# Sine token embedding, gated scan, SwiGLU and segment-interpolated GELU feed-forward layer

A Trainium2 kernel in raw Bass, and a series of changes to it. Each change is traced through the code, then its result is given.

Tokens are processed in chunks of 512, and the program is software-pipelined. Iteration i handles embedding, first norm, gated scan and second norm of chunk i, SwiGLU, third norm and the first feed-forward product of chunk i - 1, and the feed-forward finish and store of chunk i - 2. Matmuls and transposes run on the tensor engine into eight PSUM banks: four rotating `mmb`, two `trb` for transposes and two `rowb` for row results. The scalar engine evaluates activations and makes the high halves of split operands, the vector engine does statistics, scans, low halves and interpolation, gpsimd does small elementwise work and the low halves of three weights, and the sync engine issues the loads and stores. Within the iterations, apart from waits on setup work, every cross-engine order rests on a counting semaphore with a fixed number of increments per chunk, which `wait` turns into a threshold.

## The inputs

The reference program's inputs, by name, type and shape:

~~~text
x: int32 [4, 1024]
L0_tok_w1: float32 [64, 16]
L0_tok_b1: float32 [64]
L0_tok_w2: float32 [64, 64]
L0_tok_b2: float32 [64]
L0_tok_w3: float32 [64, 64]
L0_tok_b3: float32 [64]
L0_tok_wo: float32 [256, 64]
L0_tok_bo: float32 [256]
L0_tok_impulse_scale: float32 []
L0_attn_rms_mix_w: float32 [256]
L0_attn_rms_ffn_w: float32 [256]
L0_attn_Wg: float32 [256, 256]
L0_attn_bg: float32 [256]
L0_attn_Wv: float32 [256, 256]
L0_attn_bv: float32 [256]
L0_attn_Wd: float32 [256, 256]
L0_attn_bd: float32 [256]
L0_attn_W_gate: float32 [768, 256]
L0_attn_W_up: float32 [768, 256]
L0_attn_W_out: float32 [256, 768]
L0_ffn_w1: float32 [256, 1024]
L0_ffn_b1: float32 [1024]
L0_ffn_w2: float32 [1024, 256]
L0_ffn_b2: float32 [256]
~~~

## The kernel

This version passes the check below.

~~~python
from contextlib import ExitStack
import concourse.bass as bass
from concourse import mybir
F32 = mybir.dt.float32
F32R = mybir.dt.float32r
I32 = mybir.dt.int32
I16 = mybir.dt.int16
ALU = mybir.AluOpType
ACT = mybir.ActivationFunctionType
P = 128
CH = 512
NT = CH // P
BITS = 16
HID = 64
D = 256
KD = D // P
TWO_PI = 6.283185
TURNS = 30.0 / 6.283185307179586
ROUND = 12582912.0
QUANT = 256.0
SEG = 64
LN_EPS, RMS_EPS = 1e-5, 1e-6
RA = 3
RG = 3
RM = 2
def tower(nc, ids, ids_rows, w1, w2, w3, wo, bo, impulse, vectors, w_gvd, w_gu, w_out, f_w1, f_w2, f_b2,
          out):
    NTOK = ids.shape[0]
    NCH = NTOK // CH
    NPAIR = NCH // 2
    FS = w_out.shape[0] // P
    FF = f_w2.shape[0] // P
    NG = 3 * KD
    assert NCH % 2 == 0 and NCH >= 6
    with ExitStack() as ctx:
        def sb(name, shape, dt=F32):
            return ctx.enter_context(nc.sbuf_tensor(name, shape, dt))
        def sem(name):
            return ctx.enter_context(nc.semaphore(name))
        arena = sb("arena", [P, 18432])
        place = {}
        used = 0
        for name, size in (("h", 1024), ("x", 1024), ("x2", 1024), ("xn", 1024), ("x3", 512),
                           ("h3", 2048), ("gvd", 3072), ("seg", 512), ("th", 1024),
                           ("mag", 2048), ("pos", 2048), ("grid", 3072)):
            place[name] = arena[:, used:used + size]
            used += size
        rows = lambda v: v.rearrange("p (t d) -> p t d", d=D)
        h = rows(place["h"])
        x = rows(place["x"])
        x2 = rows(place["x2"])
        xn = rows(place["xn"])
        x3 = place["x3"]
        h3 = place["h3"].rearrange("p (b t d) -> p b t d", b=2, d=D)
        gvd = place["gvd"].rearrange("p (g k n) -> p g k n", g=3, k=KD)
        gate_t, val_t, dec_t = gvd[:, 0], gvd[:, 1], gvd[:, 2]
        seg = place["seg"].bitcast(I16).rearrange("p (b n) -> p b n", b=RM)
        th = place["th"].rearrange("p (b n) -> p b n", b=2)
        mag = place["mag"].bitcast(I16).rearrange("p (b n) -> p b n", n=CH)
        pos = place["pos"].bitcast(I16).rearrange("p (b n) -> p b n", n=CH)
        grid = place["grid"].rearrange("p (b e n) -> p b e n", b=RG, e=2)
        st_gvd = place["gvd"][:, 0:1536]
        st_gu = place["grid"]
        st_out = arena[:, 9728:9728 + 1536]
        st_w1 = place["mag"]
        st_w2 = place["pos"]
        assert used == 18432 and 512 + 4096 + 2048 + 3072 == 9728
        bits_i = arena[0:2 * BITS, 0:2048].bitcast(I32)
        bits_f = arena[0:2 * BITS, 0:2048].rearrange("p (j n) -> p j n", n=CH)
        sines = arena[:, 2048:4096].rearrange("p (j n) -> p j n", n=CH)
        turns = place["h3"].rearrange("p (j n) -> p j n", n=CH)
        whole = place["gvd"][:, 1536:2560].rearrange("p (b n) -> p b n", n=CH)
        wt1, wt2, wt3 = (place["gvd"][:, 2560 + n * P:2560 + (n + 1) * P] for n in range(3))
        wt1 = wt1[0:2 * BITS]
        sines3 = sb("sines3", [P, NPAIR, CH])
        xt = [sb(f"xt_{s}", [P, KD, CH], F32R) for s in ("a_hi", "a_lo", "b_hi", "b_lo")]
        xta, xtb = xt[0:2], xt[2:4]
        sw_hi = sb("sw_hi", [P, RA, CH], F32R)
        sw_lo = sb("sw_lo", [P, RA, CH], F32R)
        ffn = sb("ffn", [P, FF, CH], F32R)
        def pair(name, blocks, width):
            return [sb(f"{name}_{s}", [P, blocks, width], F32R) for s in ("hi", "lo")]
        wgvd, wgu, wout = pair("wgvd", KD, 3 * D), pair("wgu", KD, 2 * FS * P), pair("wout", FS, D)
        wf1, wf2 = pair("wf1", KD, FF * P), pair("wf2", FF, D)
        wemb = sb("wemb", [P, D])
        b2t = sb("b2t", [P, D])
        ident = sb("ident", [P, P])
        vecs = sb("vecs", [P, 3 + 5 * KD + FF])
        bias_t = vecs[:, 0:3]
        norm_w = vecs[:, 3:3 + 2 * KD].rearrange("p (n k) -> p n k", n=2)
        gvd_b = vecs[:, 3 + 2 * KD:3 + 5 * KD].rearrange("p (g k) -> p g k", g=3)
        f1_b = vecs[:, 3 + 5 * KD:]
        ids_r = place["gvd"][:, 2944:2944 + NCH * NT].bitcast(I32)
        imp = sb("imp", [P, 1])
        act_s = sb("act_s", [P, NCH * NT])
        shift = sb("shift", [2 * BITS, 1], I32)
        ones_i = sb("ones_i", [2 * BITS, 1], I32)
        bitmask = sb("bitmask", [2 * BITS, 1], I32)
        expo = sb("expo", [P, 8])
        quarter = sb("quarter", [P, 1])
        st = sb("st", [P, NT, 6])
        mv = sb("mv", [P, NT, 2])
        st3 = sb("st3", [P, NT, 6])
        mv3 = sb("mv3", [P, NT, 2])
        nmean = sb("nmean", [P, NT])
        pin = sb("pin", [P, 2 * NT])
        scales = sb("scales", [P, 2 * NT])
        ss = sb("ss", [P, NT])
        pin2 = sb("pin2", [P, NT])
        r2 = sb("r2", [P, NT])
        pin3 = sb("pin3", [P, NT])
        rstd3 = sb("rstd3", [P, NT])
        carry = sb("carry", [P, KD])
        bank = [ctx.enter_context(nc.psum_tensor(f"bank{n}", [P, CH], F32)) for n in range(8)]
        mmb = bank[0:4]
        trb = bank[4:6]
        rowb = bank[6:8]
        loads = {n: sem(f"load_{n}") for n in ("tok", "small", "gvd", "gu", "out", "w1", "w2")}
        s_const = sem("const_ready")
        s_mask = sem("mask_ready")
        s_bits = sem("bits_ready")
        s_tok_mm = sem("tok_mm")
        s_tok_t = sem("tok_turns")
        s_tok_k = sem("tok_whole")
        s_tok_r = sem("tok_reduced")
        s_tok_y = sem("tok_sine")
        s_whi = sem("weights_hi")
        s_wsc = sem("weights_scaled")
        s_wlo_v = sem("weights_lo_vector")
        s_wlo_p = sem("weights_lo_pool")
        K = {}
        def stage(name, per_chunk):
            s = sem(name)
            K[name] = per_chunk
            return (s, per_chunk)
        emb_mm, t1_mm, gvd_mm, t2_mm, t3_mm = (stage(n, k) for n, k in (
            ("emb_mm", 2), ("t1_mm", KD), ("gvd_mm", NG), ("t2_mm", 2), ("t3_mm", KD)))
        gu_mm, out_mm, t4_mm, f1_mm, f2_mm = (stage(n, k) for n, k in (
            ("gu_mm", 2 * FS), ("out_mm", FS), ("t4_mm", KD), ("f1_mm", FF), ("f2_mm", 2)))
        x3_rdy, h_rdy, t1_hi, gvd_th, sq_rdy, t3_hi = (stage(n, k) for n, k in (
            ("x3_rdy", 1), ("h_rdy", 1), ("t1_hi", KD), ("gvd_th", NG), ("sq_rdy", 1),
            ("t3_hi", KD)))
        th_rdy, sw_hi_rdy, t4_hi, mag_rdy, pos_rdy, grid_rdy = (stage(n, k) for n, k in (
            ("th_rdy", FS), ("sw_hi_rdy", FS), ("t4_hi", KD), ("mag_rdy", FF), ("pos_rdy", FF),
            ("grid_rdy", FF)))
        st_rdy, mv_rdy, xn_rdy, t1_lo, xs_rdy, scan_rdy = (stage(n, k) for n, k in (
            ("st_rdy", 1), ("mv_rdy", 1), ("xn_rdy", 1), ("t1_lo", KD), ("xs_rdy", KD),
            ("scan_rdy", KD)))
        x2_rdy, xn2_rdy, t3_lo, sg_rdy, sw_rdy, sw_lo_rdy = (stage(n, k) for n, k in (
            ("x2_rdy", 2), ("xn2_rdy", 1), ("t3_lo", KD), ("sg_rdy", FS), ("sw_rdy", FS),
            ("sw_lo_rdy", FS)))
        h3_rdy, st3_rdy, mv3_rdy, xn3_rdy, t4_lo = (stage(n, k) for n, k in (
            ("h3_rdy", 2), ("st3_rdy", 1), ("mv3_rdy", 1), ("xn3_rdy", 1), ("t4_lo", KD)))
        seg_rdy, prod_rdy, interp_rdy, gelu_rdy, q_rdy, y_rdy = (stage(n, k) for n, k in (
            ("seg_rdy", FF), ("prod_rdy", FF), ("interp_rdy", FF), ("gelu_rdy", FF),
            ("q_rdy", 2), ("y_rdy", 2)))
        carry_rdy = stage("carry_rdy", 1)
        ln1_step, ln1_rdy, x_rdy, dec_rdy, r2_step, r2_rdy, hx_rdy = (stage(n, k) for n, k in (
            ("ln1_step", 1), ("ln1_rdy", 1), ("x_rdy", 1), ("dec_rdy", KD), ("r2_step", 1),
            ("r2_rdy", 1), ("hx_rdy", 1)))
        ln3_step, ln3_rdy, diff_rdy, ffn_rdy = (stage(n, k) for n, k in (
            ("ln3_step", 1), ("ln3_rdy", 1), ("diff_rdy", FF), ("ffn_rdy", FF)))
        stored = stage("stored", 16)
        def wait(eng, what, c, n, behind=0):
            s, per = what
            value = (c - behind) * per + n
            if isinstance(c, int):
                if value > 0:
                    eng.wait_ge(s, value)
            else:
                eng.wait_ge(s, value)
        def apart(eng):
            eng.nop(nofuse=True)
        GU0, GVD0, FF20, FF10 = 0, 2 * FS, 2 * FS + NG, 2 * FS + NG + 2
        USES = FF10 + FF
        assert USES % len(mmb) == 0
        def bank_free(eng, i, first, use):
            use, back = use - len(mmb), 0
            if use < 0:
                use, back = use + USES, 1
            j = i if isinstance(i, int) else first
            while True:
                if j - back < 0:
                    return
                if use < GVD0:
                    offset = 1
                elif use < FF20:
                    offset = 0
                elif use < FF10:
                    offset = 2
                else:
                    offset = 1
                if 0 <= j - back - offset < NCH:
                    break
                use -= len(mmb)
                if use < 0:
                    use, back = use + USES, back + 1
            c = i - back - offset
            if use < GVD0:
                wait(eng, sw_rdy if use % 2 else sg_rdy, c, use // 2 + 1)
            elif use < FF20:
                wait(eng, gvd_th, c, use - GVD0 + 1)
            elif use < FF10:
                wait(eng, y_rdy, c, use - FF20 + 1)
            else:
                wait(eng, pos_rdy, c, use - FF10 + 1)
        def iterations(eng, body):
            body(0, 0, 0)
            between_first(eng)
            body(1, 1, 0)
            with eng.Fori(0, NPAIR - 1) as r:
                body(2 * r + 2, 2, r + 1)
                body(2 * r + 3, 3, r + 1)
            body(NCH, NCH, NPAIR)
            body(NCH + 1, NCH + 1, NPAIR)
        def between_first(eng):
            late[eng]()
        late = {}
        def active(first, looped_offset):
            return 0 <= first - looped_offset < NCH
        block = ctx.enter_context(nc.Block())
        @block.sync
        def _(sp):
            tok, small = loads["tok"], loads["small"]
            by_pair = ids.rearrange("(j g n) -> g j n", g=2, n=CH)
            for g in range(2):
                dst = bits_i[g * BITS:(g + 1) * BITS, :].rearrange("p (j n) -> p j n", n=CH)
                sp.dma_start(dst, by_pair[g].partition_broadcast(BITS)).then_inc(tok, 16)
            sp.wait_ge(s_const, 3)
            for g in range(2):
                c0, c1 = g * HID, (g + 1) * HID
                sp.dma_start(wt1[g * BITS:(g + 1) * BITS, c0:c1], w1).then_inc(tok, 16)
                sp.dma_start(wt2[c0:c1, c0:c1], w2).then_inc(tok, 16)
                sp.dma_start(wt3[c0:c1, c0:c1], w3).then_inc(tok, 16)
            sp.dma_start(vecs[:], vectors).then_inc(tok, 16)
            sp.dma_start(ids_r, ids_rows).then_inc(small, 16)
            sp.dma_start(imp[:], impulse.partition_broadcast(P)).then_inc(small, 16)
            sp.dma_start(b2t[:], f_b2.partition_broadcast(P)).then_inc(stored[0], 16)
            sp.dma_start(wemb[0:HID, :], wo).then_inc(small, 16)
            sp.dma_start(wemb[HID:HID + 1, :], bo.rearrange("(o d) -> o d", o=1)).then_inc(small, 16)
            for name, dst, src in (("gvd", st_gvd, w_gvd), ("gu", st_gu, w_gu), ("out", st_out, w_out),
                                   ("w1", st_w1, f_w1), ("w2", st_w2, f_w2)):
                src = src.rearrange("(k p) n -> p k n", p=P)
                sp.dma_start(dst.rearrange("p (k n) -> p k n", k=src.shape[1]), src).then_inc(loads[name], 16)
            o = out.rearrange("(c t p) d -> c p t d", t=NT, p=P)
            def body(i, first, pair_):
                if active(first, 2):
                    wait(sp, y_rdy, i - 2, 2)
                    sp.dma_start(o[i - 2], h3[:, first % 2]).then_inc(stored[0], 16)
            late[sp] = lambda: None
            iterations(sp, body)
            sp.wait_ge(stored[0], 16 * (NCH + 1))
        NTOKLOAD, NSMALL = 16 * (2 + 2 * 3 + 1), 16 * 4
        @block.gpsimd
        def _(pool):
            nc.gpsimd.memset(wt1[:], 0.0).then_inc(s_const, 1)
            nc.gpsimd.memset(wt2[:], 0.0).then_inc(s_const, 1)
            nc.gpsimd.memset(wt3[:], 0.0).then_inc(s_const, 1)
            nc.gpsimd.iota(shift[:], pattern=[[0, 1]], base=0, channel_multiplier=1).then_inc(s_const, 1)
            nc.gpsimd.memset(ones_i[:], 1).then_inc(s_const, 1)
            nc.gpsimd.memset(ident[:], 0.0).then_inc(s_const, 1)
            pool.wait_ge(s_const, 6)
            nc.gpsimd.affine_select(out=ident[:], in_=ident[:], compare_op=ALU.not_equal, fill=1.0, base=0,
                                    pattern=[[-1, P]], channel_multiplier=1).then_inc(s_const, 1)
            nc.gpsimd.memset(expo[:], -0.5).then_inc(s_const, 1)
            nc.gpsimd.memset(quarter[:], -0.25).then_inc(s_const, 1)
            pool.wait_ge(s_const, 9)
            nc.gpsimd.memset(x3[HID:HID + 1, :], 1.0).then_inc(s_const, 1)
            def setup_late():
                n = 0
                for name, stg, (hi, lo), scale, order in (("out", st_out, wout, 0.5, 0), ("w1", st_w1, wf1, QUANT, 1),
                                                          ("w2", st_w2, wf2, None, 2)):
                    flat = lambda v: v[:].rearrange("p k n -> p (k n)")
                    pool.wait_ge(s_whi, 3 + order)
                    if scale is not None:
                        nc.gpsimd.tensor_scalar(stg, stg, scale, 0.0, ALU.mult, ALU.add).then_inc(s_wsc, 1)
                        n += 1
                        pool.wait_ge(s_wsc, n)
                    nc.gpsimd.tensor_tensor(flat(lo), stg, flat(hi).bitcast(F32), ALU.subtract).then_inc(s_wlo_p, 1)
            late[pool] = setup_late
            def gelu_slot(c, k):
                if k + 1 < FF:
                    b = k + 1
                    wait(pool, grid_rdy, c, b + 1)
                    g = grid[:, b % RG]
                    nc.gpsimd.tensor_tensor(g[:, 1], g[:, 1], g[:, 0], ALU.subtract).then_inc(diff_rdy[0], 1)
                if k >= 0:
                    wait(pool, gelu_rdy, c, k + 1)
                    apart(pool)
                    nc.gpsimd.tensor_scalar(ffn[:, k], pos[:, k], 1.0, 0.0, ALU.mult, ALU.add).then_inc(ffn_rdy[0], 1)
            def body(i, first, pair_):
                if active(first, 0):
                    wait(pool, mv_rdy, i, 1)
                    apart(pool)
                    nc.gpsimd.tensor_scalar(nmean[:], mv[:, :, 0], -1.0, 0.0, ALU.mult, ALU.add)
                    nc.gpsimd.tensor_scalar(pin[:, 0:NT], mv[:, :, 1], 1.0, LN_EPS, ALU.mult, ALU.add)
                    nc.gpsimd.tensor_scalar(pin[:, NT:], mv[:, :, 1], 1.0 + RMS_EPS, RMS_EPS * LN_EPS, ALU.mult,
                                            ALU.add).then_inc(ln1_step[0], 1)
                    wait(pool, ln1_step, i, 1)
                    nc.gpsimd.tensor_tensor(scales[:], pin[:], expo[:, 0:2 * NT], ALU.pow).then_inc(ln1_rdy[0], 1)
                if active(first, 2):
                    gelu_slot(i - 2, 1)
                    gelu_slot(i - 2, 2)
                if active(first, 0):
                    wait(pool, ln1_rdy, i, 1)
                    wait(pool, h_rdy, i, 1)
                    wait(pool, x2_rdy, i, 2, behind=1)
                    apart(pool)
                    for t in range(NT):
                        ins = nc.gpsimd.tensor_scalar(x[:, t], h[:, t], nmean[:, t:t + 1], scales[:, t:t + 1],
                                                      ALU.add, ALU.mult)
                    ins.then_inc(x_rdy[0], 1)
                if active(first, 2):
                    for k in range(3, FF):
                        gelu_slot(i - 2, k)
                if active(first, 1):
                    wait(pool, mv3_rdy, i - 1, 1)
                    apart(pool)
                    nc.gpsimd.tensor_scalar(pin3[:], mv3[:, :, 1], 1.0, LN_EPS, ALU.mult, ALU.add).then_inc(ln3_step[0], 1)
                    wait(pool, ln3_step, i - 1, 1)
                    nc.gpsimd.tensor_tensor(rstd3[:], pin3[:], expo[:, 0:NT], ALU.pow).then_inc(ln3_rdy[0], 1)
                if active(first, 0):
                    for k in range(KD):
                        wait(pool, gvd_th, i, 3 * k + 3)
                        apart(pool)
                        nc.gpsimd.tensor_scalar(dec_t[:, k], dec_t[:, k], 0.499, 0.5, ALU.mult,
                                                ALU.add).then_inc(dec_rdy[0], 1)
                if active(first, 1):
                    gelu_slot(i - 1, -1)
                if active(first, 0):
                    wait(pool, sq_rdy, i, 1)
                    apart(pool)
                    nc.gpsimd.tensor_scalar(pin2[:], ss[:], 1.0 / D, RMS_EPS, ALU.mult, ALU.add).then_inc(r2_step[0], 1)
                    wait(pool, r2_step, i, 1)
                    nc.gpsimd.tensor_tensor(r2[:], pin2[:], expo[:, 0:NT], ALU.pow).then_inc(r2_rdy[0], 1)
                if active(first, 1):
                    gelu_slot(i - 1, 0)
                if active(first, 0):
                    wait(pool, xn2_rdy, i, 1)
                    nc.gpsimd.tensor_tensor(place["x2"], place["x2"], place["h"], ALU.add).then_inc(hx_rdy[0], 1)
            iterations(pool, body)
        @block.tensor
        def _(pe):
            pe.wait_ge(loads["tok"], NTOKLOAD)
            for layer, w in enumerate((wt1, wt2, wt3)):
                for j in range(NPAIR):
                    if layer == 0:
                        pe.wait_ge(s_bits, 1)
                        src = bits_f[:, j]
                    else:
                        pe.wait_ge(s_tok_y, (layer - 1) * NPAIR + j + 1)
                        pe.wait_ge(s_tok_t, (layer - 1) * NPAIR + j + 1)
                        src = sines[:, j]
                    pe.matmul(mmb[j][:], w[:], src, start=True, stop=True).then_inc(s_tok_mm, 1)
            def embed(c):
                wait(pe, x3_rdy, c, 1)
                for t in range(NT):
                    mm = pe.matmul(rowb[t // 2][:, t % 2 * D:(t % 2 + 1) * D], x3[0:HID + 1, t * P:(t + 1) * P],
                                   wemb[0:HID + 1, :], start=True, stop=True)
                    if t % 2:
                        mm.then_inc(emb_mm[0], 1)
            def to_columns(src, done):
                for k in range(KD):
                    for t in range(NT):
                        mm = pe.transpose(trb[k][:, t * P:(t + 1) * P], src[:, t, k * P:(k + 1) * P], ident[:])
                    mm.then_inc(done[0], 1)
            def product(dst, w, cols, xs):
                terms = [(w[a][:, k, cols], xs[b][:, k]) for k in range(KD) for a, b in ((0, 0), (1, 0), (0, 1))]
                for n, (lhs, rhs) in enumerate(terms):
                    mm = pe.matmul(dst, lhs, rhs, start=n == 0, stop=n == len(terms) - 1)
                return mm
            def gate_up(i, first, f):
                for e in range(2):
                    use = GU0 + 2 * f + e
                    bank_free(pe, i, first, use)
                    n = e * FS + f
                    product(mmb[use % 4][:], wgu, slice(n * P, (n + 1) * P), xta).then_inc(gu_mm[0], 1)
            def swiglu_out(c, f):
                wait(pe, sw_hi_rdy, c, f + 1)
                wait(pe, sw_lo_rdy, c, f + 1)
                a = f % RA
                for t in range(NT):
                    dst = rowb[t // 2][:, t % 2 * D:(t % 2 + 1) * D]
                    rows_ = slice(t * P, (t + 1) * P)
                    for n, (lhs, rhs) in enumerate(((sw_hi, wout[0]), (sw_hi, wout[1]), (sw_lo, wout[0]))):
                        mm = pe.matmul(dst, lhs[:, a, rows_], rhs[:, f, :], start=f == 0 and n == 0 and t % 2 == 0,
                                       stop=f == FS - 1 and n == 2 and t % 2 == 1, skip_group_check=True)
                mm.then_inc(out_mm[0], 1)
            def body(i, first, pair_):
                if active(first, 0):
                    if first == 0:
                        pe.wait_ge(loads["small"], NSMALL)
                        pe.wait_ge(s_const, 10)
                    wait(pe, h3_rdy, i - 1, 2, behind=1)
                    embed(i)
                if active(first, 1):
                    c = i - 1
                    wait(pe, t3_hi, c, KD)
                    wait(pe, t3_lo, c, KD)
                    if first == 1:
                        pe.wait_ge(s_whi, 2)
                        pe.wait_ge(s_wlo_v, 2 * KD)
                    for f in range(FS):
                        gate_up(i, first, f)
                        if f == 2:
                            if first == 1:
                                pe.wait_ge(s_wlo_p, 1)
                            if active(first, 0):
                                wait(pe, h_rdy, i, 1)
                            else:
                                wait(pe, h3_rdy, c - 1, 2)
                        if f >= 2:
                            swiglu_out(c, f - 2)
                    swiglu_out(c, FS - 2)
                if active(first, 0):
                    wait(pe, xn_rdy, i, 1)
                    to_columns(xn, t1_mm)
                if active(first, 1):
                    swiglu_out(i - 1, FS - 1)
                if active(first, 0):
                    if first == 0:
                        pe.wait_ge(s_whi, 1)
                        pe.wait_ge(s_wlo_v, KD)
                    wait(pe, t1_hi, i, KD)
                    wait(pe, t1_lo, i, KD)
                    for n in range(NG):
                        use = GVD0 + n
                        bank_free(pe, i, first, use)
                        col = (n % 3 * KD + n // 3) * P
                        product(mmb[use % 4][:], wgvd, slice(col, col + P), xta).then_inc(gvd_mm[0], 1)
                if active(first, 2):
                    c = i - 2
                    wait(pe, ffn_rdy, c, FF)
                    for t in range(NT):
                        use = FF20 + t // 2
                        if t % 2 == 0:
                            bank_free(pe, i, first, use)
                        for b in range(FF):
                            for e in range(2):
                                mm = pe.matmul(mmb[use % 4][:, t % 2 * D:(t % 2 + 1) * D], ffn[:, b, t * P:(t + 1) * P],
                                               wf2[e][:, b, :], start=b == 0 and e == 0, stop=b == FF - 1 and e == 1)
                        if t % 2:
                            mm.then_inc(f2_mm[0], 1)
                if active(first, 1):
                    wait(pe, xn3_rdy, i - 1, 1)
                    to_columns(xn, t4_mm)
                    wait(pe, t4_hi, i - 1, KD)
                    wait(pe, t4_lo, i - 1, KD)
                    if first == 1:
                        pe.wait_ge(s_wlo_p, 3)
                for b in range(FF):
                    if active(first, 1):
                        use = FF10 + b
                        bank_free(pe, i, first, use)
                        product(mmb[use % 4][:], wf1, slice(b * P, (b + 1) * P), xtb).then_inc(f1_mm[0], 1)
                    if b == 0 and active(first, 0):
                        wait(pe, scan_rdy, i, KD)
                        for half in range(2):
                            for t in (2 * half, 2 * half + 1):
                                for k in range(KD):
                                    mm = pe.transpose(trb[half][:, (t % 2 * KD + k) * P:(t % 2 * KD + k + 1) * P],
                                                      gate_t[:, k, t * P:(t + 1) * P], ident[:])
                            mm.then_inc(t2_mm[0], 1)
                if active(first, 0):
                    wait(pe, xn2_rdy, i, 1)
                    to_columns(xn, t3_mm)
            late[pe] = lambda: None
            iterations(pe, body)
        @block.scalar
        def _(act):
            for layer in range(3):
                for j in range(NPAIR):
                    act.wait_ge(s_tok_r, layer * NPAIR + j + 1)
                    dst = sines3[:, j] if layer == 2 else sines[:, j]
                    if layer == 1:
                        act.wait_ge(s_tok_mm, NPAIR + j + 1)
                    nc.scalar.activation(dst, turns[:, j], ACT.Sin, scale=TWO_PI).then_inc(s_tok_y, 1)
                if layer == 0:
                    act.wait_ge(loads["small"], NSMALL)
                    act.wait_ge(loads["gvd"], 16)
                    for k in range(KD):
                        ins = nc.scalar.activation(wgvd[0][:, k], st_gvd.rearrange("p (k n) -> p k n", k=KD)[:, k], ACT.Copy,
                                                   scale=norm_w[:, 0, k:k + 1])
                    ins.then_inc(s_whi, 1)
            act.wait_ge(loads["gu"], 16)
            for k in range(KD):
                ins = nc.scalar.activation(wgu[0][:, k], st_gu.rearrange("p (k n) -> p k n", k=KD)[:, k], ACT.Copy,
                                           scale=norm_w[:, 1, k:k + 1])
            ins.then_inc(s_whi, 1)
            def setup_late():
                for name, stg, w, scale in (("out", st_out, wout, 0.5), ("w1", st_w1, wf1, QUANT), ("w2", st_w2, wf2, 1.0)):
                    act.wait_ge(loads[name], 16)
                    nc.scalar.activation(w[0][:].rearrange("p k n -> p (k n)"), stg, ACT.Copy, scale=scale).then_inc(s_whi, 1)
            late[act] = setup_late
            def take_sines(c, parity, pair_):
                wait(act, emb_mm, c, 2, behind=1)
                half = slice(parity * HID, (parity + 1) * HID)
                src = sines3[half, pair_] if isinstance(pair_, int) else sines3[half, bass.ds(pair_, 1), :].rearrange("p o n -> p (o n)")
                nc.scalar.activation(x3[0:HID, :], src, ACT.Copy).then_inc(x3_rdy[0], 1)
            def hi_parts(c, mm, dst, done):
                for k in range(KD):
                    wait(act, mm, c, k + 1)
                    nc.scalar.activation(dst[0][:, k], trb[k][:], ACT.Copy).then_inc(done[0], 1)
            def grid_values(c, b):
                wait(act, seg_rdy, c, b + 1)
                wait(act, gelu_rdy, c, b - RG + 1)
                g = grid[:, b % RG]
                nc.scalar.activation(g[:, 0], seg[:, b % RM], ACT.Gelu, scale=-1.0 / QUANT)
                nc.scalar.activation(g[:, 1], seg[:, b % RM], ACT.Gelu, scale=-1.0 / QUANT,
                                     bias=quarter[:]).then_inc(grid_rdy[0], 1)
            act.wait_ge(s_tok_y, 3 * NPAIR)
            take_sines(0, 0, 0)
            act.wait_ge(s_mask, 6)
            def body(i, first, pair_):
                parity = first % 2
                if active(first, 0):
                    wait(act, hx_rdy, i, 1, behind=1)
                    for t in range(NT):
                        if t % 2 == 0:
                            wait(act, emb_mm, i, t // 2 + 1)
                        if isinstance(i, int):
                            s = act_s[:, NT * i + t:NT * i + t + 1]
                        else:
                            s = act_s[:, bass.ds(NT * i + t, 1)]
                        ins = nc.scalar.activation(h[:, t], rowb[t // 2][:, t % 2 * D:(t % 2 + 1) * D], ACT.Copy, scale=s)
                    ins.then_inc(h_rdy[0], 1)
                if active(first, 1):
                    c = i - 1
                    if first == 1:
                        act.wait_ge(s_wlo_p, 3)
                        act.wait_ge(s_wlo_v, 2 * KD)
                    for f in range(FS + 1):
                        if f < FS:
                            wait(act, gu_mm, c, 2 * f + 1)
                            wait(act, sw_lo_rdy, c, f - 1)
                            nc.scalar.activation(th[:, f % 2], mmb[(GU0 + 2 * f) % 4][:], ACT.Tanh,
                                                 scale=0.5).then_inc(th_rdy[0], 1)
                        if f >= 1:
                            wait(act, sw_rdy, c, f)
                            wait(act, out_mm, c, f - RA)
                            nc.scalar.activation(sw_hi[:, (f - 1) % RA], th[:, (f - 1) % 2], ACT.Copy).then_inc(sw_hi_rdy[0], 1)
                        if active(first, 2) and 1 + f + 2 < FF:
                            grid_values(i - 2, 1 + f + 2)
                elif active(first, 2):
                    for b in range(3, FF):
                        grid_values(i - 2, b)
                if active(first, 0):
                    hi_parts(i, t1_mm, xta, t1_hi)
                    wait(act, t2_mm, i, 2, behind=1)
                    for n in range(NG):
                        g, k = n % 3, n // 3
                        wait(act, gvd_mm, i, n + 1)
                        nc.scalar.activation(gvd[:, g, k], mmb[(GVD0 + n) % 4][:], ACT.Tanh, bias=gvd_b[:, g, k:k + 1],
                                             scale=1.0 if g == 1 else 0.5).then_inc(gvd_th[0], 1)
                if active(first, 1):
                    hi_parts(i - 1, t4_mm, xtb, t4_hi)
                for b in range(FF):
                    if active(first, 1):
                        c = i - 1
                        src = mmb[(FF10 + b) % 4][:]
                        wait(act, f1_mm, c, b + 1)
                        nc.scalar.activation(mag[:, b], src, ACT.Abs, bias=f1_b[:, b:b + 1]).then_inc(mag_rdy[0], 1)
                        nc.scalar.activation(pos[:, b], src, ACT.Relu, bias=f1_b[:, b:b + 1]).then_inc(pos_rdy[0], 1)
                        if b in (1, 3, 5):
                            grid_values(c, b // 2)
                    if b == 3 and active(first, 0):
                        wait(act, x2_rdy, i, 2)
                        for t in range(NT):
                            ins = nc.scalar.activation(trb[t // 2][:, t % 2 * D:(t % 2 + 1) * D], x2[:, t], ACT.Square,
                                                       accum_out=ss[:, t:t + 1])
                        ins.then_inc(sq_rdy[0], 1)
                if active(first, 0):
                    take_sines(i + 1, 1 - parity, pair_ if parity == 0 else (pair_ + 1) % NPAIR)
                if active(first, 0):
                    hi_parts(i, t3_mm, xta, t3_hi)
            iterations(act, body)
        @block.vector
        def _(dve):
            V = nc.vector
            dve.wait_ge(s_const, 5)
            V.tensor_scalar(shift[:], shift[:], BITS - 1, None, ALU.bitwise_and).then_inc(s_mask, 1)
            dve.wait_ge(s_mask, 1)
            V.tensor_tensor(bitmask[:], ones_i[:], shift[:], ALU.logical_shift_left).then_inc(s_mask, 1)
            dve.wait_ge(loads["tok"], NTOKLOAD)
            dve.wait_ge(s_mask, 2)
            V.tensor_tensor(bits_i, bits_i, bitmask[:].broadcast_to([2 * BITS, NPAIR * CH]), ALU.bitwise_and).then_inc(s_mask, 1)
            dve.wait_ge(s_mask, 3)
            V.tensor_scalar(arena[0:2 * BITS, 0:2048], bits_i, 0.0, 0.5, ALU.is_gt, ALU.subtract).then_inc(s_bits, 1)
            V.tensor_scalar(bias_t, bias_t, TURNS, None, ALU.mult).then_inc(s_bits, 1)
            dve.wait_ge(s_bits, 2)
            def split_lo(stg, w, n):
                v = stg.rearrange("p (k n) -> p k n", k=KD)
                for k in range(KD):
                    V.scalar_tensor_tensor(out=w[1][:, k], in0=v[:, k], scalar=norm_w[:, n, k:k + 1],
                                           in1=w[0][:, k].bitcast(F32), op0=ALU.mult, op1=ALU.subtract).then_inc(s_wlo_v, 1)
            for layer in range(3):
                for j in range(NPAIR):
                    n = layer * NPAIR + j
                    scale = 2 * TURNS if layer == 0 else TURNS
                    dve.wait_ge(s_tok_mm, n + 1)
                    if layer:
                        dve.wait_ge(s_tok_y, n - NPAIR + 1)
                    V.tensor_scalar(turns[:, j], mmb[j][:], scale, bias_t[:, layer:layer + 1], ALU.mult,
                                    ALU.add).then_inc(s_tok_t, 1)
                    dve.wait_ge(s_tok_t, n + 1)
                    V.tensor_scalar(whole[:, j % 2], turns[:, j], ROUND, ROUND, ALU.add, ALU.subtract).then_inc(s_tok_k, 1)
                    dve.wait_ge(s_tok_k, n + 1)
                    V.tensor_tensor(turns[:, j], turns[:, j], whole[:, j % 2], ALU.subtract).then_inc(s_tok_r, 1)
            dve.wait_ge(loads["small"], NSMALL)
            V.tensor_scalar(ids_r[:], ids_r[:], (1 << BITS) - 1, None, ALU.bitwise_and).then_inc(s_mask, 1)
            dve.wait_ge(s_mask, 4)
            V.tensor_scalar(act_s[:], ids_r[:], 1.0, imp[:, 0:1], ALU.min, ALU.mult).then_inc(s_mask, 1)
            V.tensor_scalar(gvd_b[:, 0], gvd_b[:, 0], 0.5, None, ALU.mult)
            V.tensor_scalar(gvd_b[:, 2], gvd_b[:, 2], 0.5, None, ALU.mult)
            V.tensor_scalar(f1_b[:], f1_b[:], QUANT, None, ALU.mult)
            dve.wait_ge(stored[0], 16)
            V.tensor_scalar(b2t[:], b2t[:], QUANT, None, ALU.mult).then_inc(s_mask, 1)
            dve.wait_ge(s_whi, 1)
            split_lo(st_gvd, wgvd, 0)
            dve.wait_ge(s_whi, 2)
            split_lo(st_gu, wgu, 1)
            late[dve] = lambda: None
            def lo_parts(c, hi_done, dst, done):
                for k in range(KD):
                    wait(dve, hi_done, c, k + 1)
                    V.tensor_tensor(dst[1][:, k], trb[k][:], dst[0][:, k].bitcast(F32), ALU.subtract).then_inc(done[0], 1)
            def segments(c, b):
                wait(dve, mag_rdy, c, b + 1)
                wait(dve, grid_rdy, c, b - RM + 1)
                V.tensor_scalar(seg[:, b % RM], mag[:, b], 32768 - SEG, None, ALU.bitwise_and)
                V.tensor_scalar(mag[:, b], mag[:, b], SEG - 1, None, ALU.bitwise_and).then_inc(seg_rdy[0], 1)
            def interpolate(c, b):
                g = grid[:, b % RG]
                wait(dve, diff_rdy, c, b + 1)
                wait(dve, seg_rdy, c, b + 1)
                V.tensor_tensor(g[:, 1], g[:, 1], mag[:, b], ALU.mult).then_inc(prod_rdy[0], 1)
                wait(dve, prod_rdy, c, b + 1)
                V.scalar_tensor_tensor(out=g[:, 0], in0=g[:, 1], scalar=1.0 / SEG, in1=g[:, 0], op0=ALU.mult,
                                       op1=ALU.add).then_inc(interp_rdy[0], 1)
                if b + 2 < FF:
                    segments(c, b + 2)
                wait(dve, interp_rdy, c, b + 1)
                wait(dve, pos_rdy, c, b + 1)
                V.scalar_tensor_tensor(out=pos[:, b], in0=g[:, 0], scalar=QUANT, in1=pos[:, b], op0=ALU.mult,
                                       op1=ALU.add).then_inc(gelu_rdy[0], 1)
            def stats(src, st_, mv_, c, s_stage, m_stage):
                for t in range(NT):
                    ins = V.bn_stats(st_[:, t], src(t))
                ins.then_inc(s_stage[0], 1)
                wait(dve, s_stage, c, 1)
                apart(dve)
                for t in range(NT):
                    ins = V.bn_aggr(mv_[:, t], st_[:, t])
                ins.then_inc(m_stage[0], 1)
            def body(i, first, pair_):
                parity = first % 2
                if active(first, 0):
                    wait(dve, x_rdy, i, 1, behind=1)
                    wait(dve, h_rdy, i, 1)
                    stats(lambda t: h[:, t], st, mv, i, st_rdy, mv_rdy)
                def first_norm():
                    wait(dve, ln1_rdy, i, 1)
                    wait(dve, h_rdy, i, 1)
                    wait(dve, t3_mm, i, KD, behind=1)
                    for t in range(NT):
                        ins = V.tensor_scalar(xn[:, t], h[:, t], mv[:, t, 0:1], scales[:, NT + t:NT + t + 1],
                                              ALU.subtract, ALU.mult)
                    ins.then_inc(xn_rdy[0], 1)
                if active(first, 1):
                    c = i - 1
                    for f in range(FS):
                        gate, up = mmb[(GU0 + 2 * f) % 4][:], mmb[(GU0 + 2 * f + 1) % 4][:]
                        wait(dve, th_rdy, c, f + 1)
                        V.scalar_tensor_tensor(out=th[:, f % 2], in0=th[:, f % 2], scalar=1.0, in1=gate, op0=ALU.add,
                                               op1=ALU.mult).then_inc(sg_rdy[0], 1)
                        wait(dve, gu_mm, c, 2 * f + 2)
                        wait(dve, sg_rdy, c, f + 1)
                        V.tensor_tensor(th[:, f % 2], th[:, f % 2], up, ALU.mult).then_inc(sw_rdy[0], 1)
                        if active(first, 2):
                            interpolate(i - 2, 1 + f)
                        wait(dve, sw_hi_rdy, c, f + 1)
                        V.tensor_tensor(sw_lo[:, f % RA], th[:, f % 2], sw_hi[:, f % RA].bitcast(F32),
                                        ALU.subtract).then_inc(sw_lo_rdy[0], 1)
                        if f == 1 and active(first, 0):
                            first_norm()
                    if active(first, 0):
                        lo_parts(i, t1_hi, xta, t1_lo)
                    if active(first, 2):
                        interpolate(i - 2, FF - 1)
                    wait(dve, stored, c, 0)
                    for half in range(2):
                        wait(dve, hx_rdy, c, 1)
                        wait(dve, out_mm, c, FS)
                        V.tensor_tensor(h3[:, 1 - parity, 2 * half:2 * half + 2].rearrange("p t d -> p (t d)"), rowb[half][:],
                                        x2[:, 2 * half:2 * half + 2].rearrange("p t d -> p (t d)"),
                                        ALU.add).then_inc(h3_rdy[0], 1)
                    wait(dve, h3_rdy, c, 2)
                    stats(lambda t: h3[:, 1 - parity, t], st3, mv3, c, st3_rdy, mv3_rdy)
                else:
                    if active(first, 0):
                        first_norm()
                        lo_parts(i, t1_hi, xta, t1_lo)
                    if active(first, 2):
                        for b in range(1, FF):
                            interpolate(i - 2, b)
                if active(first, 0):
                    for k in range(KD):
                        wait(dve, gvd_th, i, 3 * k + 2)
                        V.scalar_tensor_tensor(out=val_t[:, k], in0=gate_t[:, k], scalar=1.0, in1=val_t[:, k], op0=ALU.add,
                                               op1=ALU.mult).then_inc(xs_rdy[0], 1)
                    for k in range(KD):
                        wait(dve, dec_rdy, i, k + 1)
                        wait(dve, xs_rdy, i, k + 1)
                        start = carry[:, k:k + 1] if parity else 0.0
                        V.tensor_tensor_scan(gate_t[:, k], dec_t[:, k], val_t[:, k], start, ALU.mult, ALU.add).then_inc(scan_rdy[0], 1)
                if active(first, 1):
                    c = i - 1
                    wait(dve, ln3_rdy, c, 1)
                    if active(first, 0):
                        wait(dve, t1_mm, i, KD)
                    for t in range(NT):
                        ins = V.tensor_scalar(xn[:, t], h3[:, 1 - parity, t], mv3[:, t, 0:1], rstd3[:, t:t + 1],
                                              ALU.subtract, ALU.mult)
                    ins.then_inc(xn3_rdy[0], 1)
                if active(first, 0) and parity == 0:
                    wait(dve, scan_rdy, i, KD)
                    V.tensor_copy(carry[:], gate_t[:, :, CH - 1]).then_inc(carry_rdy[0], 1)
                if active(first, 2):
                    c = i - 2
                    for half in range(2):
                        b = mmb[(FF20 + half) % 4]
                        wait(dve, f2_mm, c, half + 1)
                        V.tensor_tensor(b[:].bitcast(I32).rearrange("p (t d) -> p t d", t=2), b[:].rearrange("p (t d) -> p t d", t=2),
                                        b2t[:].rearrange("p (o d) -> p o d", o=1).broadcast_to([P, 2, D]), ALU.add).then_inc(q_rdy[0], 1)
                    for half in range(2):
                        b = mmb[(FF20 + half) % 4]
                        res = h3[:, parity, 2 * half:2 * half + 2].rearrange("p t d -> p (t d)")
                        wait(dve, q_rdy, c, half + 1)
                        V.scalar_tensor_tensor(out=res, in0=b[:].bitcast(I32), scalar=1.0 / QUANT, in1=res, op0=ALU.mult,
                                               op1=ALU.add).then_inc(y_rdy[0], 1)
                if active(first, 1):
                    lo_parts(i - 1, t4_hi, xtb, t4_lo)
                    segments(i - 1, 0)
                if active(first, 0):
                    for half in range(2):
                        v = slice(2 * half, 2 * half + 2)
                        flat = lambda a: a[:, v].rearrange("p t d -> p (t d)")
                        wait(dve, t2_mm, i, half + 1)
                        wait(dve, x_rdy, i, 1)
                        V.scalar_tensor_tensor(out=flat(x2), in0=trb[half][:], scalar=0.5, in1=flat(x), op0=ALU.mult,
                                               op1=ALU.add).then_inc(x2_rdy[0], 1)
                if active(first, 1):
                    segments(i - 1, 1)
                    interpolate(i - 1, 0)
                if active(first, 0):
                    wait(dve, r2_rdy, i, 1)
                    if active(first, 1):
                        wait(dve, t4_mm, i - 1, KD)
                    for t in range(NT):
                        ins = V.tensor_scalar(xn[:, t], x2[:, t], r2[:, t:t + 1], None, ALU.mult)
                    ins.then_inc(xn2_rdy[0], 1)
                    lo_parts(i, t3_hi, xta, t3_lo)
            iterations(dve, body)
def kernel(**inputs):
    import numpy as _np
    import concourse.bacc as _bacc
    from concourse import mybir as _mybir
    from concourse.bass_utils import run_bass_kernel_spmd as _run
    a = {k: _np.asarray(v) for k, v in inputs.items()}
    batch, length = a["x"].shape
    t = "L0_tok_"
    g = "L0_attn_"
    f = "L0_ffn_"
    vectors = [_np.concatenate([a[t + n], a[t + n]]) for n in ("b1", "b2", "b3")]
    for name in (g + "rms_mix_w", g + "rms_ffn_w", g + "bg", g + "bv", g + "bd", f + "b1"):
        vectors += list(a[name].reshape(-1, P))
    laid = [
        ("ids", a["x"].reshape(-1)), ("ids_rows", a["x"].reshape(-1, P).T),
        ("t_w1", a[t + "w1"].T), ("t_w2", a[t + "w2"].T), ("t_w3", a[t + "w3"].T),
        ("t_wo", a[t + "wo"].T), ("t_bo", a[t + "bo"]),
        ("impulse", a[t + "impulse_scale"].reshape(1)),
        ("vectors", _np.stack(vectors, axis=1)),
        ("w_gvd", _np.concatenate([a[g + "Wg"].T, a[g + "Wv"].T, a[g + "Wd"].T], axis=1)),
        ("w_gu", _np.concatenate([a[g + "W_gate"].T, a[g + "W_up"].T], axis=1)),
        ("w_out", a[g + "W_out"].T),
        ("f_w1", a[f + "w1"]), ("f_w2", a[f + "w2"]), ("f_b2", a[f + "b2"]),
    ]
    nc = _bacc.Bacc("TRN2", target_bir_lowering=False, num_devices=1)
    arrays, args = {}, []
    for name, v in laid:
        v = _np.ascontiguousarray(v)
        arrays[name] = v
        args.append(nc.dram_tensor(name, v.shape, _mybir.dt.from_np(v.dtype), kind="ExternalInput").ap())
    width = a[t + "wo"].shape[0]
    o = nc.dram_tensor("out", (batch * length, width), _mybir.dt.float32, kind="ExternalOutput").ap()
    tower(nc, *args, o)
    r = _run(nc, [arrays], core_ids=[0])
    return r.results[0]["out"].reshape(batch, length, width)
~~~

## The check

Each version is built for the chip and then run in the instruction-level simulator with its race detector on. The run must end, and the outputs must be finite and agree with the reference within bounds. A version can fail by a data race (a PSUM bank conflict among them), a semaphore race, a deadlock, NaN or inf, wrong values, a read of memory that it has not written, or a refusal by the build. The simulator fills memory that was never written with NaN and refuses most reads of bytes that still belong to an earlier tile.

## Change 1, to the kernel above

~~~diff
--- before.py
+++ after.py
@@ -304,6 +304,7 @@
                 if active(first, 0):
                     wait(pool, ln1_rdy, i, 1)
                     wait(pool, h_rdy, i, 1)
+                    wait(pool, xn_rdy, i, 1)
                     wait(pool, x2_rdy, i, 2, behind=1)
                     apart(pool)
                     for t in range(NT):
@@ -407,6 +408,7 @@
                                 pe.wait_ge(s_wlo_p, 1)
                             if active(first, 0):
                                 wait(pe, h_rdy, i, 1)
+                                wait(pe, st_rdy, i, 1)
                             else:
                                 wait(pe, h3_rdy, c - 1, 2)
                         if f >= 2:
~~~

The change adds two waits: gpsimd waits on `xn_rdy` before writing `x`, and the tensor engine waits on `st_rdy` before its first `swiglu_out` when a new chunk is active. Two things are to be checked: whether the vector engine can reach `first_norm` without anything gpsimd issues after its new wait, and whether `stats` can raise `st_rdy` without anything the tensor engine issues after its own.

`xn_rdy` is raised once per chunk, by the last instruction of `first_norm`, which waits for `ln1_rdy`, `h_rdy` and the previous chunk's `t3_mm`. gpsimd issues `ln1_rdy` earlier in the same iteration. In a full iteration the vector engine first passes `interpolate(i - 2, 1)` and `interpolate(i - 2, 2)`, which need diffs 1 and 2. Those come from `gelu_slot` with k of 0, in the preceding iteration, and k of 1, ahead of the new wait. The `th_rdy` and `sw_hi_rdy` it needs at f of 0 and 1 come from the scalar engine, and `gu_mm` from the tensor engine. So `first_norm` needs nothing behind gpsimd's new wait.

`st_rdy` rises once per chunk, after the vector engine has waited for `x_rdy` of chunk i - 1, which gpsimd raises in the preceding iteration, and `h_rdy` of chunk i. `h_rdy` needs `hx_rdy` of chunk i - 1 and `emb_mm` of chunk i; the tensor engine issues `embed(i)` at the top of its body, ahead of the wait. Its gate and up products for f of 0 to 2 also precede it. No circle forms, and both thresholds, i + 1, are reached.

Verdict: it passes the check.

Result: the version passed the check.

## Change 2, to the kernel above

~~~diff
--- before.py
+++ after.py
@@ -613,7 +613,6 @@
             V.tensor_scalar(gvd_b[:, 0], gvd_b[:, 0], 0.5, None, ALU.mult)
             V.tensor_scalar(gvd_b[:, 2], gvd_b[:, 2], 0.5, None, ALU.mult)
             V.tensor_scalar(f1_b[:], f1_b[:], QUANT, None, ALU.mult)
-            dve.wait_ge(stored[0], 16)
             V.tensor_scalar(b2t[:], b2t[:], QUANT, None, ALU.mult).then_inc(s_mask, 1)
             dve.wait_ge(s_whi, 1)
             split_lo(st_gvd, wgvd, 0)
~~~

The change removes the vector engine's wait for 16 on `stored` that stood before the scaling of `b2t` by `QUANT`. Two things are to be checked: whether the counts in `wait(dve, stored, c, 0)` and in the final wait of the sync block still name the intended stores, and whether the load of `b2t` is ordered before the `V.tensor_scalar` that rewrites it.

The load of `b2t` still ends in `.then_inc(stored[0], 16)`. `wait(dve, stored, c, 0)` asks for 16c, which is that load plus stores 0 to c - 2. Store c - 1 is issued only after a `y_rdy` that the vector engine raises later in the same iteration, so the count cannot be filled by it. The final wait, `16 * (NCH + 1)`, is one load plus NCH stores. These counts still name what they should.

The scaling of `b2t` comes after `dve.wait_ge(loads["small"], NSMALL)`, where 64 is all four `small` loads in full. One of them, `wemb[0:HID, :]`, is issued after the `b2t` load on the same sync queue and has 64 rows on both sides, so it is split over all 16 DMA engines. The Trainium skill's page "DMA: Bandwidth & Descriptors" states that each engine's semaphore increment lands only after every earlier write from that engine. All 16 increments of that load therefore imply that every engine's part of `b2t` has landed before the vector engine rewrites it.

Verdict: it passes the check.

Result: the version passed the check.

## Change 3, to the kernel above

~~~diff
--- before.py
+++ after.py
@@ -428,6 +428,9 @@
                         bank_free(pe, i, first, use)
                         col = (n % 3 * KD + n // 3) * P
                         product(mmb[use % 4][:], wgvd, slice(col, col + P), xta).then_inc(gvd_mm[0], 1)
+                if active(first, 1):
+                    wait(pe, xn3_rdy, i - 1, 1)
+                    to_columns(xn, t4_mm)
                 if active(first, 2):
                     c = i - 2
                     wait(pe, ffn_rdy, c, FF)
@@ -442,8 +445,6 @@
                         if t % 2:
                             mm.then_inc(f2_mm[0], 1)
                 if active(first, 1):
-                    wait(pe, xn3_rdy, i - 1, 1)
-                    to_columns(xn, t4_mm)
                     wait(pe, t4_hi, i - 1, KD)
                     wait(pe, t4_lo, i - 1, KD)
                     if first == 1:
~~~

The change moves the tensor engine's wait on `xn3_rdy` and the `t4_mm` transposes of `xn` ahead of the `f2_mm` matmuls. Two things are to be checked: whether the vector engine can raise `xn3_rdy` without waiting on that iteration's `f2_mm`, and whether the previous contents of `trb` have been read by both `hi_parts` and `lo_parts` before the transposes overwrite them.

On the vector engine the loop ending in `ins.then_inc(xn3_rdy[0], 1)` stands before `wait(dve, f2_mm, c, half + 1)`. What precedes it needs, among others, `gu_mm`, `out_mm`, `t1_mm`, `gvd_th`, `dec_rdy` and `ln3_rdy`. The tensor engine issues the `gu_mm`, `out_mm`, `t1_mm` and `gvd_mm` work ahead of the moved lines. gpsimd reaches `ln3_rdy` and `dec_rdy` through `gelu_slot` for chunk i - 2, which waits on `grid_rdy` and `gelu_rdy`, never on `f2_mm`. So `xn3_rdy` arrives without the delayed matmuls.

With a new chunk active, `trb` last held the `t1_mm` transposes. `wait(pe, t1_hi, i, KD)` and `wait(pe, t1_lo, i, KD)`, each covering both banks, stand before the `gvd_mm` products, hence before the moved lines. At `first == NCH` no new chunk exists; `trb` last held the `t3_mm` transposes, and the body opens with waits for `t3_hi` and `t3_lo`. The `f2_mm` matmuls write `mmb`, other banks, so their accumulation is untouched. The `t4_hi` and `t4_lo` waits still precede the later `t2_mm` transposes into `trb`.

Verdict: it passes the check.

Result: the version passed the check.
